# Weight buffering, start-up load order and event placement, and first-tile folds in a DLRM tower

A Trainium2 kernel in raw Bass, reviewed for correctness before it was run.

## The reference

~~~python
import numpy as np
import jax
import jax.numpy as jnp
def _softmax(x, axis=-1):
    return jax.nn.softmax(x, axis=axis)
def _gelu(x):
    return jax.nn.gelu(x, approximate=True)
def _silu(x):
    return jax.nn.silu(x)
def _sigmoid(x):
    return jax.nn.sigmoid(x)
def _layernorm(x, axis=-1, eps=1e-05):
    m = jnp.mean(x, axis=axis, keepdims=True)
    v = jnp.var(x, axis=axis, keepdims=True)
    return (x - m) / jnp.sqrt(v + eps)
def _scatter_add(tgt, idx, src, axis=0):
    return tgt.at[idx].add(src)
def _segment_sum(src, seg, n):
    return jax.ops.segment_sum(src, seg, n)
kernel_name = 'mk_dlrm_tower_d1_rec_r8_a99a77'
def setup_inputs(seed: int=0):
    np.random.seed(seed)
    _w = jnp.asarray
    def _rec_inputs():
        import jax
        import jax.numpy as jnp
        _tk = jax.random.key(seed)
        dense_ctx = jax.random.normal(jax.random.fold_in(_tk, 190), (2048, 16), jnp.float32)
        ids = jnp.stack([jax.random.randint(jax.random.fold_in(_tk, 200 + f), (2048,), 0, v, jnp.int32) for f, v in enumerate([125000, 1000, 1000, 1000, 12500, 1250, 12500, 1250, 1250, 1000, 1000, 125000, 12500, 125000, 12500, 1000, 1000, 12500, 12500, 12500, 1250, 12500, 1000, 1000, 1250, 1000, 1000, 1000, 1250, 1250, 1250, 1000])], axis=1)
        tbl_0 = 0.05 * jax.random.normal(jax.random.fold_in(_tk, 500 + 0), (125000, 64), jnp.float32)
        tbl_1 = 0.05 * jax.random.normal(jax.random.fold_in(_tk, 500 + 1), (1000, 64), jnp.float32)
        tbl_2 = 0.05 * jax.random.normal(jax.random.fold_in(_tk, 500 + 2), (1000, 64), jnp.float32)
        tbl_3 = 0.05 * jax.random.normal(jax.random.fold_in(_tk, 500 + 3), (1000, 64), jnp.float32)
        tbl_4 = 0.05 * jax.random.normal(jax.random.fold_in(_tk, 500 + 4), (12500, 64), jnp.float32)
        tbl_5 = 0.05 * jax.random.normal(jax.random.fold_in(_tk, 500 + 5), (1250, 64), jnp.float32)
        tbl_6 = 0.05 * jax.random.normal(jax.random.fold_in(_tk, 500 + 6), (12500, 64), jnp.float32)
        tbl_7 = 0.05 * jax.random.normal(jax.random.fold_in(_tk, 500 + 7), (1250, 64), jnp.float32)
        tbl_8 = 0.05 * jax.random.normal(jax.random.fold_in(_tk, 500 + 8), (1250, 64), jnp.float32)
        tbl_9 = 0.05 * jax.random.normal(jax.random.fold_in(_tk, 500 + 9), (1000, 64), jnp.float32)
        tbl_10 = 0.05 * jax.random.normal(jax.random.fold_in(_tk, 500 + 10), (1000, 64), jnp.float32)
        tbl_11 = 0.05 * jax.random.normal(jax.random.fold_in(_tk, 500 + 11), (125000, 64), jnp.float32)
        tbl_12 = 0.05 * jax.random.normal(jax.random.fold_in(_tk, 500 + 12), (12500, 64), jnp.float32)
        tbl_13 = 0.05 * jax.random.normal(jax.random.fold_in(_tk, 500 + 13), (125000, 64), jnp.float32)
        tbl_14 = 0.05 * jax.random.normal(jax.random.fold_in(_tk, 500 + 14), (12500, 64), jnp.float32)
        tbl_15 = 0.05 * jax.random.normal(jax.random.fold_in(_tk, 500 + 15), (1000, 64), jnp.float32)
        tbl_16 = 0.05 * jax.random.normal(jax.random.fold_in(_tk, 500 + 16), (1000, 64), jnp.float32)
        tbl_17 = 0.05 * jax.random.normal(jax.random.fold_in(_tk, 500 + 17), (12500, 64), jnp.float32)
        tbl_18 = 0.05 * jax.random.normal(jax.random.fold_in(_tk, 500 + 18), (12500, 64), jnp.float32)
        tbl_19 = 0.05 * jax.random.normal(jax.random.fold_in(_tk, 500 + 19), (12500, 64), jnp.float32)
        tbl_20 = 0.05 * jax.random.normal(jax.random.fold_in(_tk, 500 + 20), (1250, 64), jnp.float32)
        tbl_21 = 0.05 * jax.random.normal(jax.random.fold_in(_tk, 500 + 21), (12500, 64), jnp.float32)
        tbl_22 = 0.05 * jax.random.normal(jax.random.fold_in(_tk, 500 + 22), (1000, 64), jnp.float32)
        tbl_23 = 0.05 * jax.random.normal(jax.random.fold_in(_tk, 500 + 23), (1000, 64), jnp.float32)
        tbl_24 = 0.05 * jax.random.normal(jax.random.fold_in(_tk, 500 + 24), (1250, 64), jnp.float32)
        tbl_25 = 0.05 * jax.random.normal(jax.random.fold_in(_tk, 500 + 25), (1000, 64), jnp.float32)
        tbl_26 = 0.05 * jax.random.normal(jax.random.fold_in(_tk, 500 + 26), (1000, 64), jnp.float32)
        tbl_27 = 0.05 * jax.random.normal(jax.random.fold_in(_tk, 500 + 27), (1000, 64), jnp.float32)
        tbl_28 = 0.05 * jax.random.normal(jax.random.fold_in(_tk, 500 + 28), (1250, 64), jnp.float32)
        tbl_29 = 0.05 * jax.random.normal(jax.random.fold_in(_tk, 500 + 29), (1250, 64), jnp.float32)
        tbl_30 = 0.05 * jax.random.normal(jax.random.fold_in(_tk, 500 + 30), (1250, 64), jnp.float32)
        tbl_31 = 0.05 * jax.random.normal(jax.random.fold_in(_tk, 500 + 31), (1000, 64), jnp.float32)
        _rk = jax.random.fold_in(_tk, 7)
        W_top1 = 0.0441942 * jax.random.normal(jax.random.fold_in(_tk, 801), (512, 512), jnp.float32)
        W_top2 = 0.0441942 * jax.random.normal(jax.random.fold_in(_tk, 802), (512, 256), jnp.float32)
        W_top3 = 0.0625 * jax.random.normal(jax.random.fold_in(_tk, 803), (256, 1), jnp.float32)
        b_top1 = jnp.zeros((512,), jnp.float32)
        b_top2 = jnp.zeros((256,), jnp.float32)
        return (dense_ctx, ids, tbl_0, tbl_1, tbl_2, tbl_3, tbl_4, tbl_5, tbl_6, tbl_7, tbl_8, tbl_9, tbl_10, tbl_11, tbl_12, tbl_13, tbl_14, tbl_15, tbl_16, tbl_17, tbl_18, tbl_19, tbl_20, tbl_21, tbl_22, tbl_23, tbl_24, tbl_25, tbl_26, tbl_27, tbl_28, tbl_29, tbl_30, tbl_31, W_top1, b_top1, W_top2, b_top2, W_top3)
    dense_ctx, ids, tbl_0, tbl_1, tbl_2, tbl_3, tbl_4, tbl_5, tbl_6, tbl_7, tbl_8, tbl_9, tbl_10, tbl_11, tbl_12, tbl_13, tbl_14, tbl_15, tbl_16, tbl_17, tbl_18, tbl_19, tbl_20, tbl_21, tbl_22, tbl_23, tbl_24, tbl_25, tbl_26, tbl_27, tbl_28, tbl_29, tbl_30, tbl_31, W_top1, b_top1, W_top2, b_top2, W_top3 = _rec_inputs()
    def _L0_rec_setup():
        import jax, jax.numpy as jnp
        import numpy as np
        FIELDS = 32
        EMBED = 64
        BATCH = 1024
        PAIR = FIELDS * (FIELDS - 1) // 2
        def _pair_ids(fields):
            pairs = np.array([(i, j) for i in range(fields - 1) for j in range(i + 1, fields)], dtype=np.int32)
            return (jnp.asarray(pairs[:, 0]), jnp.asarray(pairs[:, 1]))
        key = jax.random.key(seed)
        k1, k2 = jax.random.split(key)
        inputs = jax.random.normal(k1, (BATCH, FIELDS, EMBED), dtype=jnp.float32)
        w = 0.05 * jax.random.normal(k2, (PAIR, EMBED, EMBED), dtype=jnp.float32)
        return {'inputs': inputs, 'w': w}
    _L0_rec_all = _L0_rec_setup()
    _L0_rec_in = {k: v for k, v in _L0_rec_all.items() if k in ('w',)}
    del _L0_rec_all
    return {'dense_ctx': dense_ctx, 'ids': ids, 'tbl_0': tbl_0, 'tbl_1': tbl_1, 'tbl_2': tbl_2, 'tbl_3': tbl_3, 'tbl_4': tbl_4, 'tbl_5': tbl_5, 'tbl_6': tbl_6, 'tbl_7': tbl_7, 'tbl_8': tbl_8, 'tbl_9': tbl_9, 'tbl_10': tbl_10, 'tbl_11': tbl_11, 'tbl_12': tbl_12, 'tbl_13': tbl_13, 'tbl_14': tbl_14, 'tbl_15': tbl_15, 'tbl_16': tbl_16, 'tbl_17': tbl_17, 'tbl_18': tbl_18, 'tbl_19': tbl_19, 'tbl_20': tbl_20, 'tbl_21': tbl_21, 'tbl_22': tbl_22, 'tbl_23': tbl_23, 'tbl_24': tbl_24, 'tbl_25': tbl_25, 'tbl_26': tbl_26, 'tbl_27': tbl_27, 'tbl_28': tbl_28, 'tbl_29': tbl_29, 'tbl_30': tbl_30, 'tbl_31': tbl_31, 'W_top1': W_top1, 'b_top1': b_top1, 'W_top2': W_top2, 'b_top2': b_top2, 'W_top3': W_top3, 'L0_rec_w': _L0_rec_in['w']}
def reference(dense_ctx, ids, tbl_0, tbl_1, tbl_2, tbl_3, tbl_4, tbl_5, tbl_6, tbl_7, tbl_8, tbl_9, tbl_10, tbl_11, tbl_12, tbl_13, tbl_14, tbl_15, tbl_16, tbl_17, tbl_18, tbl_19, tbl_20, tbl_21, tbl_22, tbl_23, tbl_24, tbl_25, tbl_26, tbl_27, tbl_28, tbl_29, tbl_30, tbl_31, W_top1, b_top1, W_top2, b_top2, W_top3, L0_rec_w):
    import jax
    import jax.numpy as jnp
    def _L0_rec_ref(inputs, w):
        import jax, jax.numpy as jnp
        import numpy as np
        FIELDS = 32
        EMBED = 64
        BATCH = 1024
        PAIR = FIELDS * (FIELDS - 1) // 2
        def _pair_ids(fields):
            pairs = np.array([(i, j) for i in range(fields - 1) for j in range(i + 1, fields)], dtype=np.int32)
            return (jnp.asarray(pairs[:, 0]), jnp.asarray(pairs[:, 1]))
        ids_x, ids_y = _pair_ids(FIELDS)
        p = inputs[:, ids_x, :]
        q = inputs[:, ids_y, :]
        pw = jnp.einsum('bpi,pij->bpj', p, w)
        out = jnp.einsum('bpj,bpj->bp', pw, q)
        return out
    e = jnp.stack([tbl_0[ids[:, 0]], tbl_1[ids[:, 1]], tbl_2[ids[:, 2]], tbl_3[ids[:, 3]], tbl_4[ids[:, 4]], tbl_5[ids[:, 5]], tbl_6[ids[:, 6]], tbl_7[ids[:, 7]], tbl_8[ids[:, 8]], tbl_9[ids[:, 9]], tbl_10[ids[:, 10]], tbl_11[ids[:, 11]], tbl_12[ids[:, 12]], tbl_13[ids[:, 13]], tbl_14[ids[:, 14]], tbl_15[ids[:, 15]], tbl_16[ids[:, 16]], tbl_17[ids[:, 17]], tbl_18[ids[:, 18]], tbl_19[ids[:, 19]], tbl_20[ids[:, 20]], tbl_21[ids[:, 21]], tbl_22[ids[:, 22]], tbl_23[ids[:, 23]], tbl_24[ids[:, 24]], tbl_25[ids[:, 25]], tbl_26[ids[:, 26]], tbl_27[ids[:, 27]], tbl_28[ids[:, 28]], tbl_29[ids[:, 29]], tbl_30[ids[:, 30]], tbl_31[ids[:, 31]]], axis=1)
    z = _L0_rec_ref(e, L0_rec_w)
    z = z.reshape(z.shape[0], -1)
    h = jnp.concatenate([z, dense_ctx], axis=1)
    h = jnp.maximum(h @ W_top1 + b_top1, 0.0)
    h = jnp.maximum(h @ W_top2 + b_top2, 0.0)
    y = h @ W_top3
    return y
_drawn_inputs = setup_inputs
def setup_inputs(seed=0):
    import zlib
    import numpy as np
    out = dict(_drawn_inputs(seed))
    spreads = {'b_top1': (0.0, 0.1), 'b_top2': (0.0, 0.1)}
    factors = {'tbl_0': 6.305,
     'tbl_1': 5.962,
     'tbl_2': 5.844,
     'tbl_3': 5.538,
     'tbl_4': 4.872,
     'tbl_5': 6.279,
     'tbl_6': 5.496,
     'tbl_7': 4.922,
     'tbl_8': 5.735,
     'tbl_9': 5.592,
     'tbl_10': 5.69,
     'tbl_11': 5.374,
     'tbl_12': 5.344,
     'tbl_13': 5.157,
     'tbl_14': 5.902,
     'tbl_15': 5.59,
     'tbl_16': 5.172,
     'tbl_17': 5.959,
     'tbl_18': 5.068,
     'tbl_19': 5.357,
     'tbl_20': 5.117,
     'tbl_21': 5.738,
     'tbl_22': 5.961,
     'tbl_23': 5.823,
     'tbl_24': 5.973,
     'tbl_25': 5.197,
     'tbl_26': 5.745,
     'tbl_27': 5.66,
     'tbl_28': 5.843,
     'tbl_29': 5.661,
     'tbl_30': 5.509,
     'tbl_31': 6.114}
    for name, (base, spread) in spreads.items():
        noise = np.random.default_rng([zlib.crc32(name.encode()), seed]).standard_normal(out[name].shape)
        drawn = base * np.exp(spread * noise) if base else spread * noise
        out[name] = jnp.asarray(drawn.astype(out[name].dtype))
    for name, factor in factors.items():
        out[name] = (out[name] * factor).astype(out[name].dtype)
    return out
~~~

## The kernel before

This version passed the check below.

~~~python
from contextlib import ExitStack
import concourse.bass as bass
from concourse import mybir
BATCH, FIELDS, EMBED, CTX = 2048, 32, 64, 16
HID1, HID2 = 512, 256
P = 128
TILE = 512
TILES = BATCH // TILE
SUBS = TILE // P
DUOS, QUADS = FIELDS // 2, FIELDS // 4
PART, BLOCK = EMBED // 2, 32
PAIRS = FIELDS * (FIELDS - 1) // 2
KTILES = 4
MLP_STEPS = HID1 // P + HID2 // P + 1
def pair_index(i, j):
    i, j = min(i, j), max(i, j)
    return i * (FIELDS - 1) - i * (i - 1) // 2 + j - i - 1
def order_groups():
    low = []
    for m in range(13, 1, -1):
        low += [(m, q) for q in range(QUADS - 1, m // 2, -1)]
    low += [(m, q) for q in range(QUADS - 1, 0, -1) for m in (1, 0)]
    groups = [("low", low[k:k + 2]) for k in range(0, len(low), 2)]
    for at, q in ((2, 7), (7, 5), (18, 3), (29, 1)):
        groups.insert(at, ("star", (q, q - 1)))
    return groups
GROUPS = order_groups()
NGROUP = len(GROUPS)
SLOTS4 = 4
def star_units(qa, qb):
    a, b = [4 * qa + k for k in range(4)], [4 * qb + k for k in range(4)]
    return [((a[2], (a[0], a[1])), (a[1], (a[0], a[3]))),
            ((b[0], (b[2], b[3])), (b[1], (b[0], b[3]))),
            ((b[2], (b[1], b[3])), (a[3], (a[0], a[2])))]
UNITS = [(g, p) for g in range(NGROUP) for p in range(4 if GROUPS[g][0] == "low" else 3)]
NUNIT = len(UNITS)
FIRST = [min((u for u, (g, _) in enumerate(UNITS) if g == k), default=NUNIT) for k in range(NGROUP + 1)]
ROUNDS = [(t, g) for t in range(TILES) for g in range(NGROUP)]
def unit0(G):
    t, g = divmod(G, NGROUP)
    return NUNIT * t + FIRST[g]
def sources(u):
    g, p = UNITS[u]
    kind, what = GROUPS[g]
    if kind == "low":
        return (what[p % 2][0],)
    return tuple(side[0] // 2 for side in star_units(*what)[p])
def duos_needed(u):
    g, p = UNITS[u]
    kind, what = GROUPS[g]
    if kind == "low":
        m, q = what[p % 2]
        return (m, 2 * q, 2 * q + 1)
    return tuple({f // 2 for s, fs in star_units(*what)[p] for f in (s, *fs)})
def quad_of(u):
    g, p = UNITS[u]
    return GROUPS[g][1][p % 2][1] if GROUPS[g][0] == "low" else None
ALL_UNITS = range(NUNIT)
FIRST_DUO = [min(u for u in ALL_UNITS if m in duos_needed(u)) for m in range(DUOS)]
FIRST_SOURCE = [min(u for u in ALL_UNITS if m in sources(u)) for m in range(DUOS)]
FINAL_DUO = [max(u for u in ALL_UNITS if m in (sources(u) if GROUPS[UNITS[u][0]][0] == "low" else duos_needed(u))) for m in range(DUOS)]
FIRST_QUAD = [min((u for u in ALL_UNITS if quad_of(u) == q), default=-1) for q in range(QUADS)]
FINAL_QUAD = [max((u for u in ALL_UNITS if quad_of(u) == q), default=-1) for q in range(QUADS)]
STARS = [g for g in range(NGROUP) if GROUPS[g][0] == "star"]
STAR_GROUP = {GROUPS[g][1][0]: g for g in STARS}
FINAL_STAR = {q: FIRST[g] + 2 for q, g in STAR_GROUP.items()}
ROUNDS_KT = NGROUP // KTILES
W_SLOTS, W_PART = 64, 8
W_PARTS = W_SLOTS // W_PART
PARTS_TILE = NGROUP * SLOTS4 // W_PART
MAIN = 3
P_ROUNDS = 4
PAST = 3
E_SLOTS, MIX_SLOTS = 8, 4
Q_SLOTS = 8
G_SLOTS = 6
COMPARED = (13, 12, 11)
CHUNK = 125
TABLE_ROWS = {26: 1000, 27: 1000, 24: 1250, 25: 1000, 22: 1000, 23: 1000}
OH_PAIRS = 4
CHUNKS = {f: n // CHUNK for f, n in TABLE_ROWS.items()}
COMPARED_FIELDS = [2 * m + x for m in COMPARED for x in range(2)]
MOST_CHUNKS = max(CHUNKS.values())
IOTA = {}
for _n in sorted(set(CHUNKS.values())):
    IOTA[_n] = sum(IOTA_N for IOTA_N in IOTA)
OH_STEPS = [(m, k, [x for x in range(2) if k < CHUNKS[2 * m + x]]) for m in COMPARED
            for k in range(max(CHUNKS[2 * m], CHUNKS[2 * m + 1]))]
OH_MADE = [sum(len(OH_STEPS[j][2]) for j in range(i + 1)) for i in range(len(OH_STEPS))]
ARRIVE = (13, 15, 12, 14, 11, *range(10, -1, -1))
def foldable(g):
    return GROUPS[g][0] == "low"
MLP_AT = (6, 10, 14, 18, 22, 26, 30)
V_FOLDS = sorted((t, g - 1) for t in range(1, TILES) for g in MLP_AT if foldable(g - 1))
UNFOLDED = {0: range(24), 1: (11, 27), 2: (11, 27), 3: (11, 27, 30, 31)}
FOLDS = [(t, g) for t, g in ROUNDS if foldable(g) and g not in UNFOLDED[t] and (t, g) not in V_FOLDS]
def z_row(rr, p, x, n, star):
    return 32 * (2 * (p % 2) + x) + 4 * rr + n + (2 if star and p >= 2 else 0)
def w1_rows():
    rows = [0] * (KTILES * P)
    ctx = 0
    for g, (kind, what) in enumerate(GROUPS):
        kt, rr = divmod(g, ROUNDS_KT)
        if kind == "low":
            for p, (m, q) in enumerate(what):
                for x in range(2):
                    for n in range(4):
                        rows[kt * P + z_row(rr, p, x, n, False)] = pair_index(2 * m + x, 4 * q + n)
        else:
            for p, unit in enumerate(star_units(*what)):
                for x, (s, fs) in enumerate(unit):
                    for n, f in enumerate(fs):
                        rows[kt * P + z_row(rr, p, x, n, True)] = pair_index(s, f)
            for x in range(2):
                for n in range(2):
                    rows[kt * P + z_row(rr, 3, x, n, True)] = PAIRS + ctx
                    ctx += 1
    return rows
DUO_AT = (-9, -7, -5, -3, -1, 1, 3, 5, 7, 9, 11, 13, 15, 17, 19, 21)
def order_events():
    due = {}
    def put(n, event):
        due.setdefault(n, []).append(event)
    for t in range(TILES):
        at, last = {}, 0
        for m in ARRIVE if t == 0 else range(DUOS - 1, -1, -1):
            j = DUOS - 1 - m
            if t == 0:
                n = max(min(FIRST_DUO[m] - 1, unit0(DUO_AT[j] + 1) if j > 12 else NUNIT), 0)
            else:
                n = min(unit0(NGROUP * t + DUO_AT[j]), NUNIT * t + FIRST_DUO[m])
            at[m] = last = max(n, last)
            put(at[m], ("duo", t, m))
        for q in range(QUADS - 1, -1, -1):
            g = STAR_GROUP[q if q % 2 else q + 1]
            put(max(unit0(max(NGROUP * t + g - 2 - q % 2, 0)), at[2 * q], at[2 * q + 1]), ("mix", t, q))
        if t:
            for n, g in enumerate(MLP_AT):
                put(unit0(NGROUP * t + g), ("mlp", t - 1, n))
    ev = []
    for G, (t, g) in enumerate(ROUNDS):
        for u in range(FIRST[g], FIRST[g + 1]):
            ev += due.get(NUNIT * t + u, [])
            ev.append(("unit", t, u))
        ev.append(("end", t, g))
        if G >= PAST:
            pt, pg = ROUNDS[G - PAST]
            ev.append(("reduce", pt, pg))
            if pg % ROUNDS_KT == ROUNDS_KT - 1:
                ev.append(("z", pt, pg // ROUNDS_KT))
    ev += [("reduce", *ROUNDS[-k]) for k in range(PAST, 0, -1)] + [("z", TILES - 1, KTILES - 1)]
    return ev + [("mlp", TILES - 1, n) for n in range(MLP_STEPS)]
EVENTS = order_events()
EVICTED, X_FREE, MIXED, TRANSPOSED, KEPT = {}, {}, {}, {}, {}
_x = 0
for _e in EVENTS:
    if _e[0] in ("duo", "mlp"):
        EVICTED[_e] = len(EVICTED) + 1
        X_FREE[_e] = _x
        if _e[0] == "mlp" or _e[1] or _e[2] not in COMPARED:
            _x = EVICTED[_e]
    if _e[0] == "duo":
        TRANSPOSED[_e[1:]] = len(TRANSPOSED) + 1
        if _e[2] > 1:
            KEPT[_e[1:]] = len(KEPT) + 1
    elif _e[0] == "mix":
        MIXED[_e] = len(MIXED) + 1
GATHERED_DUOS = [_e[1:] for _e in EVENTS if _e[0] == "duo" and (_e[1] or _e[2] not in COMPARED)]
RING = {duo: n for n, duo in enumerate(GATHERED_DUOS)}
DUO_GATHERS = 2 * SUBS
FREE_ROUNDS, FREE_GATHERS, PACE, LEAD = 20, 128, 0.67, 3
PASSES, DUOS_DUE, DUE, NEEDED = 0, 0, [], []
for _kind, _t, _n in EVENTS:
    if _kind == "end":
        DUE.append(PASSES)
        NEEDED.append(DUO_GATHERS * DUOS_DUE)
    DUOS_DUE += _kind == "duo" and (_t, _n) in RING
    PASSES += {"unit": 1, "reduce": 2.3 - ((_t, _n) in FOLDS or (_t, _n) in V_FOLDS), "mlp": 4.2 if _n < MLP_STEPS - 1 else 2.2,
               "duo": 0.8}.get(_kind, 0)
def gathers_before(G):
    folds = len([1 for t, g in FOLDS if FREE_ROUNDS <= NGROUP * t + g < G])
    return max(FREE_GATHERS + int(PACE * (DUE[G] - DUE[FREE_ROUNDS])) - folds, NEEDED[min(G + LEAD, NGROUP * TILES - 1)])
def dlrm_tower(nc, const, ids, ids_c, wsrc, w1, w2, w3, b1, b2, ctx_t, tables, out):
    F32, I32 = mybir.dt.float32, mybir.dt.int32
    ALU, ACT = mybir.AluOpType, mybir.ActivationFunctionType
    LOW, UP = slice(0, EMBED), slice(EMBED, P)
    with ExitStack() as stack:
        def sb(name, shape, dt=F32):
            return stack.enter_context(nc.sbuf_tensor(name, shape, dt))
        def sem(name):
            return stack.enter_context(nc.semaphore(name))
        const_sb = sb("const_sb", [P, const.shape[1]])
        ident = const_sb[:, 0:P]
        sel_duo = const_sb[:, P:P + 62]
        sel_quad = const_sb[:, P + 62:P + 122]
        idx = sb("idx", [P, TILES, FIELDS * SUBS], I32)
        emb = sb("emb", [P, G_SLOTS, SUBS, P])
        e_t = sb("e_t", [P, E_SLOTS + MIX_SLOTS, TILE])
        quad_t = sb("quad_t", [P, Q_SLOTS, 2, TILE])
        w_sb = sb("w_sb", [P, W_SLOTS, P])
        prod = sb("prod", [P, 8 * P_ROUNDS, TILE])
        z_sb = sb("z_sb", [P, 2, KTILES, TILE])
        h1 = sb("h1", [P, HID1 // P, TILE])
        h2 = sb("h2", [P, HID2 // P, TILE])
        w1_sb = sb("w1_sb", [P, KTILES, HID1])
        w2_sb = sb("w2_sb", [P, HID1 // P, HID2])
        w3_sb = sb("w3_sb", [P, HID2 // P])
        b1_sb = sb("b1_sb", [P, HID1 // P])
        b2_sb = sb("b2_sb", [P, HID2 // P])
        main_ps = stack.enter_context(nc.psum_tensor("main_ps", [P, 2 * MAIN, TILE], F32))
        z_ps = stack.enter_context(nc.psum_tensor("z_ps", [P, TILE], F32))
        x_ps = stack.enter_context(nc.psum_tensor("x_ps", [P, TILE], F32))
        const_in = sem("const_in")
        mlp_in = sem("mlp_in")
        ctx_in = [sem("ctx_in"), sem("ctx_in_last")]
        idx_in = [sem("idx_first"), sem("idx_rest")]
        compare_in = [sem(f"compare_in{m}") for m in COMPARED]
        w_in = [sem(f"w_in{k}") for k in range(W_PARTS)]
        gathered = [sem(f"gathered{s}") for s in range(G_SLOTS)]
        hot_made = sem("hot_made")
        hot_used = sem("hot_used")
        transposed = sem("transposed")
        kept = sem("kept")
        evicted = sem("evicted")
        mixed = sem("mixed")
        mains = sem("mains")
        products = sem("products")
        dma_folded = [sem(f"dma_folded{k}") for k in range(4)]
        v_folded = sem("v_folded")
        reduced = sem("reduced")
        z_out = sem("z_out")
        mlp_ps = sem("mlp_ps")
        y_out = sem("y_out")
        block = stack.enter_context(nc.Block())
        def e_slot(m):
            return (DUOS - 1 - m) % E_SLOTS
        def e_duo(m):
            return e_t[:, e_slot(m), :]
        def two_of_e(first, second):
            flat = e_t[:, :, :].rearrange("p s n -> p (s n)")
            return bass.AP(e_t, TILE * first, [list(flat.ap[0]), [TILE * (second - first), 2], [1, TILE]])
        def star_operand(qa, qb, p):
            if p == 0:
                return two_of_e(e_slot(2 * qa), E_SLOTS)
            if p == 1:
                return two_of_e(e_slot(2 * qb + 1), E_SLOTS + 1)
            return two_of_e(E_SLOTS + 2, E_SLOTS + 3)
        def quad_slot(t, q):
            return ((QUADS - 1) * t + QUADS - 1 - q) % Q_SLOTS
        def mlp_bank(t, n):
            return main_ps[:, n, :] if t == TILES - 1 and n < 2 * MAIN else x_ps[:, :]
        def duo_bank(t, m):
            if t or m not in COMPARED:
                return x_ps[:, :]
            i = COMPARED.index(m)
            return main_ps[:, 2 * MAIN - 2 + i, :] if i < 2 else z_ps[:, :]
        def prod_tile(G, p, x):
            return 8 * (G % P_ROUNDS) + 2 * p + x
        z_flat = z_sb[:, :, :, :].rearrange("p a k n -> p (a k n)")
        h1_flat, h2_flat = h1[:, :, :].rearrange("p k n -> p (k n)"), h2[:, :, :].rearrange("p k n -> p (k n)")
        homes = {26: (h1_flat, 0), 27: (h1_flat, 512), 25: (h1_flat, 1024), 22: (h1_flat, 1536), 23: (h2_flat, 0),
                 24: (z_flat, TILE * len(COMPARED_FIELDS))}
        def table(f):
            home, at = homes[f]
            return home[0:CHUNK, at:at + EMBED * CHUNKS[f]]
        def compared_ids(f):
            i = COMPARED_FIELDS.index(f)
            return z_flat[:, TILE * i:TILE * i + TILE].bitcast(I32)
        def hot(i, x):
            return prod[0:CHUNK, 8 * (P_ROUNDS - 1) + 2 * (i % OH_PAIRS) + x, :]
        @block.gpsimd
        def _(pool):
            pool.wait_ge(idx_in[0], 16)
            pool.nop(nofuse=True)
            def gather(n, k):
                t, m = GATHERED_DUOS[n]
                if k == 0 and t and GATHERED_DUOS[n - 1][0] == 0:
                    pool.wait_ge(idx_in[1], 16)
                    pool.nop(nofuse=True)
                if k == 0 and n >= G_SLOTS:
                    pool.wait_ge(transposed, TRANSPOSED[GATHERED_DUOS[n - G_SLOTS]])
                    pool.nop(nofuse=True)
                odd, s = divmod(k, SUBS)
                f = 2 * m + odd
                pool.indirect_dma_start(
                    out=emb[:, n % G_SLOTS, s, odd * EMBED:(odd + 1) * EMBED], out_offset=None,
                    in_=tables[f], in_offset=bass.IndirectOffsetOnAxis(
                        ap=idx[:, t, f * SUBS + s:f * SUBS + s + 1], axis=0),
                ).then_inc(gathered[n % G_SLOTS], 16)
            def fold(t, g):
                n = FOLDS.index((t, g))
                s = prod_tile(NGROUP * t + g, 0, 0)
                pool.wait_ge(products, unit0(NGROUP * t + g + 1))
                pool.nop(nofuse=True)
                pool.dma_start(prod[:, s:s + 4, :].rearrange("p a n -> p (a n)"), prod[:, s + 4:s + 8, :].rearrange("p a n -> p (a n)"),
                               accum_op=ALU.add).then_inc(dma_folded[n % 4], 16)
            todo = [(n, k) for n in range(len(GATHERED_DUOS)) for k in range(DUO_GATHERS)]
            total, seen = len(todo), 0
            for kind, t, n in EVENTS:
                if kind == "duo" and (t, n) in RING:
                    while todo and todo[0][0] <= RING[t, n]:
                        gather(*todo.pop(0))
                    seen = RING[t, n] + 1
                elif kind == "end":
                    room = len([k for k in todo if k[0] < seen + G_SLOTS])
                    if NGROUP * t + n >= FREE_ROUNDS:
                        room = min(room, gathers_before(NGROUP * t + n) - (total - len(todo)))
                    for _ in range(room):
                        gather(*todo.pop(0))
                    if (t, n) in FOLDS:
                        fold(t, n)
            for s in range(G_SLOTS):
                pool.wait_ge(gathered[s], 16 * DUO_GATHERS * len([n for n in range(len(GATHERED_DUOS)) if n % G_SLOTS == s]))
        @block.sync
        def _(sp):
            def load_weights(n):
                if n >= W_PARTS:
                    t, k = divmod(n - W_PARTS, PARTS_TILE)
                    sp.wait_ge(mains, unit0(NGROUP * t + 2 * k + 2))
                a, s = W_PART * (n % PARTS_TILE), W_PART * (n % W_PARTS)
                sp.dma_start(w_sb[:, s:s + W_PART, :], wsrc[:, a:a + W_PART, :]).then_inc(w_in[n % W_PARTS], 16)
            def load_compared(i):
                m = COMPARED[i]
                at = TILE * COMPARED_FIELDS.index(2 * m)
                sp.dma_start(z_flat[:, at:at + 2 * TILE].bitcast(I32), ids_c[i:i + 1, :].partition_broadcast(P)).then_inc(compare_in[i], 16)
                for f in (2 * m, 2 * m + 1):
                    sp.dma_start(table(f), tables[f].rearrange("(p k) e -> p (k e)", p=CHUNK)).then_inc(compare_in[i], 16)
            sp.dma_start(idx[:, 0, :], ids[:, 0, :]).then_inc(idx_in[0], 16)
            sp.dma_start(const_sb[:, :], const).then_inc(const_in, 16)
            load_compared(0)
            load_compared(1)
            load_weights(0)
            load_compared(2)
            sp.wait_ge(gathered[0], 16 * DUO_GATHERS)
            for n in range(1, W_PARTS):
                load_weights(n)
            sp.dma_start(idx[:, 1:, :], ids[:, 1:, :]).then_inc(idx_in[1], 16)
            for dst, src in ((w1_sb, w1), (w2_sb, w2)):
                sp.dma_start(dst[:, :, :], src).then_inc(mlp_in, 16)
            for dst, src in ((w3_sb, w3), (b1_sb, b1), (b2_sb, b2)):
                sp.dma_start(dst[:, :], src).then_inc(mlp_in, 16)
            for kind, t, n in EVENTS:
                if kind == "end":
                    part = PARTS_TILE * t + n // 2 + W_PARTS
                    if n % 2 and part < PARTS_TILE * TILES:
                        load_weights(part)
                elif kind == "z":
                    for i, g in enumerate(STARS):
                        kt, rr = divmod(g, ROUNDS_KT)
                        if kt != n:
                            continue
                        sp.wait_ge(z_out, KTILES * t + n + 1)
                        for x in range(2):
                            row, f = z_row(rr, 3, x, 0, True), 4 * i + 2 * x
                            sp.dma_start(z_sb[row:row + 2, t % 2, n, :], ctx_t[f:f + 2, t * TILE:(t + 1) * TILE]).then_inc(ctx_in[n == KTILES - 1], 16)
                elif kind == "mlp" and n == MLP_STEPS - 1:
                    sp.wait_ge(evicted, EVICTED["mlp", t, n])
                    sp.dma_start(out[:, t * TILE:(t + 1) * TILE], h1[0:1, 0, :]).then_inc(y_out, 16)
            sp.wait_ge(y_out, 16 * TILES)
        @block.tensor
        def _(pe):
            def transpose_duo(t, m):
                n = RING[t, m]
                pe.wait_ge(gathered[n % G_SLOTS], 16 * DUO_GATHERS * (n // G_SLOTS + 1))
                if X_FREE["duo", t, m]:
                    pe.wait_ge(evicted, X_FREE["duo", t, m])
                for s in range(SUBS):
                    last = nc.tensor.transpose(x_ps[:, s * P:(s + 1) * P], emb[:, n % G_SLOTS, s, :], ident)
                last.then_inc(transposed, 1)
            def select_duo(m):
                pe.wait_ge(compare_in[COMPARED.index(m)], 3 * 16)
                bank = duo_bank(0, m)
                mine = [i for i, step in enumerate(OH_STEPS) if step[0] == m]
                for i in mine:
                    _, k, xs = OH_STEPS[i]
                    pe.wait_ge(hot_made, OH_MADE[i])
                    for x in xs:
                        f = 2 * m + x
                        last = nc.tensor.matmul(bank[EMBED * x:EMBED * x + EMBED, :], table(f)[:, EMBED * k:EMBED * k + EMBED], hot(i, x),
                                                start=(k == 0), stop=(k == CHUNKS[f] - 1))
                    last.then_inc(hot_used, 1)
                pe.wait_ge(hot_used, mine[-1] + 1)
                pe.nop(nofuse=True).then_inc(transposed, 1)
            def main_products(t, u):
                n = NUNIT * t + u
                g, p = UNITS[u]
                for d in range(DUOS - 1, -1, -1):
                    if FIRST_SOURCE[d] == u:
                        if d > 1:
                            pe.wait_ge(kept, KEPT[t, d])
                        else:
                            pe.wait_ge(evicted, EVICTED["duo", t, d])
                if g % 2 == 0 and p == 0:
                    part = PARTS_TILE * t + g // 2
                    pe.wait_ge(w_in[part % W_PARTS], 16 * (part // W_PARTS + 1))
                if n >= MAIN:
                    pe.wait_ge(products, n - MAIN + 1)
                elif n == MAIN - 1:
                    pe.wait_ge(evicted, max(EVICTED["duo", 0, m] for m in COMPARED[:2]))
                slot, w = 2 * (n % MAIN), (NGROUP * SLOTS4 * t + SLOTS4 * g + p) % W_SLOTS
                kind, what = GROUPS[g]
                if kind == "low":
                    low = up = what[p % 2][0]
                else:
                    low, up = (side[0] // 2 for side in star_units(*what)[p])
                nc.tensor.matmul(main_ps[:, slot, :], w_sb[LOW, w, :], e_duo(low)[LOW, :], start=True, stop=True)
                nc.tensor.matmul(main_ps[:, slot + 1, :], w_sb[UP, w, :], e_duo(up)[UP, :], start=True, stop=True).then_inc(mains, 1)
            def reduce_round(t, g):
                G = NGROUP * t + g
                kt, rr = divmod(g, ROUNDS_KT)
                if rr == 0 and KTILES * t + kt > 0:
                    pe.wait_ge(z_out, KTILES * t + kt)
                elif rr == 0:
                    pe.wait_ge(evicted, EVICTED["duo", 0, COMPARED[2]])
                pe.wait_ge(products, unit0(G + 1))
                star = GROUPS[g][0] == "star"
                if (t, g) in V_FOLDS:
                    pe.wait_ge(v_folded, V_FOLDS.index((t, g)) + 1)
                    units = 2
                elif (t, g) in FOLDS:
                    n = FOLDS.index((t, g))
                    pe.wait_ge(dma_folded[n % 4], 16 * (n // 4 + 1))
                    units = 2
                else:
                    units = 3 if star else 4
                for p in range(units):
                    if star:
                        s = 2 * rr + (p >= 2)
                        lhs = sel_duo[:, 30 - 2 * s:62 - 2 * s]
                    else:
                        lhs = sel_quad[:, 28 - 4 * rr:60 - 4 * rr]
                    for x in range(2):
                        q = 2 * (p % 2) + x
                        last = nc.tensor.matmul(z_ps[32 * q:32 * q + 32, :], lhs, prod[:, prod_tile(G, p, x), :], start=(rr == 0 and p < 2),
                                                stop=(rr == ROUNDS_KT - 1 and p + 2 >= units))
                last.then_inc(reduced, 1)
            def mlp(t, n):
                bank = mlp_bank(t, n)
                if t == 0 and n == 0:
                    pe.wait_ge(mlp_in, 5 * 16)
                pe.wait_ge(evicted, EVICTED["mlp", t, 0] - 1 if t == TILES - 1 and n else X_FREE["mlp", t, n])
                if t == TILES - 1:
                    pe.wait_ge(products, NUNIT * TILES)
                depth = HID2 // P if n == MLP_STEPS - 1 else KTILES
                for k in range(depth):
                    if n < HID1 // P:
                        if n == 0 and k in (0, KTILES - 1):
                            pe.wait_ge(z_out, KTILES * (t + 1) - (k == 0))
                            rows = len([g for g in STARS if (g // ROUNDS_KT == KTILES - 1) == (k == KTILES - 1)])
                            pe.wait_ge(ctx_in[k == KTILES - 1], 16 * 2 * rows * (t + 1))
                        lhs, rhs, dst = w1_sb[:, k, n * P:(n + 1) * P], z_sb[:, t % 2, k, :], bank
                    elif n < MLP_STEPS - 1:
                        m = n - HID1 // P
                        if m == 0:
                            pe.wait_ge(evicted, EVICTED["mlp", t, k])
                        lhs, rhs, dst = w2_sb[:, k, m * P:(m + 1) * P], h1[:, k, :], bank
                    else:
                        pe.wait_ge(evicted, EVICTED["mlp", t, HID1 // P + k])
                        lhs, rhs, dst = w3_sb[:, k:k + 1], h2[:, k, :], bank[0:1, :]
                    last = nc.tensor.matmul(dst, lhs, rhs, start=(k == 0), stop=(k == depth - 1))
                last.then_inc(mlp_ps, 1)
            pe.wait_ge(const_in, 16)
            for kind, t, n in EVENTS:
                if kind == "duo" and (t, n) in RING:
                    transpose_duo(t, n)
                elif kind == "duo":
                    select_duo(n)
                elif kind == "unit":
                    main_products(t, n)
                elif kind == "reduce":
                    reduce_round(t, n)
                elif kind == "mlp":
                    mlp(t, n)
        @block.vector
        def _(dve):
            def compare_duo(m):
                if m == COMPARED[0]:
                    dve.wait_ge(const_in, 16)
                dve.wait_ge(compare_in[COMPARED.index(m)], 3 * 16)
                for i, (d, k, xs) in enumerate(OH_STEPS):
                    if d != m:
                        continue
                    if i >= OH_PAIRS:
                        dve.wait_ge(hot_used, i - OH_PAIRS + 1)
                    for x in xs:
                        f = 2 * m + x
                        at = P + 122 + IOTA[CHUNKS[f]] + k
                        nc.vector.tensor_scalar(hot(i, x), compared_ids(f)[0:CHUNK, :], const_sb[0:CHUNK, at:at + 1], None, ALU.is_equal)\
                          .then_inc(hot_made, 1)
            def product(t, u):
                n = NUNIT * t + u
                g, p = UNITS[u]
                G = NGROUP * t + g
                kind, what = GROUPS[g]
                dve.wait_ge(mains, n + 1)
                if p == 0 and G >= P_ROUNDS:
                    dve.wait_ge(reduced, G - P_ROUNDS + 1)
                elif p == 0 and G == P_ROUNDS - 1:
                    dve.wait_ge(hot_used, len(OH_STEPS))
                if kind == "star":
                    if p == 0:
                        dve.wait_ge(mixed, MIXED["mix", t, what[1]])
                    e_q = star_operand(*what, p)
                else:
                    q = what[p % 2][1]
                    if FIRST_QUAD[q] == u:
                        dve.wait_ge(evicted, max(EVICTED["duo", t, 2 * q], EVICTED["duo", t, 2 * q + 1]))
                    e_q = quad_t[:, quad_slot(t, q), p // 2:p // 2 + 1, :].to_broadcast([P, 2, TILE])
                slot, s = 2 * (n % MAIN), prod_tile(G, p, 0)
                nc.vector.tensor_tensor(prod[:, s:s + 2, :], main_ps[:, slot:slot + 2, :], e_q, ALU.mult).then_inc(products, 1)
                if (t, g) in V_FOLDS and p == 3:
                    dve.wait_ge(products, n + 1)
                    s = prod_tile(G, 0, 0)
                    nc.vector.tensor_tensor(prod[:, s:s + 4, :], prod[:, s:s + 4, :], prod[:, s + 4:s + 8, :], ALU.add).then_inc(v_folded, 1)
            for kind, t, n in EVENTS:
                if kind == "duo" and (t, n) not in RING:
                    compare_duo(n)
                elif kind == "unit":
                    product(t, n)
        @block.scalar
        def _(act):
            def keep_duo(t, m):
                act.wait_ge(transposed, TRANSPOSED[t, m])
                if DUOS - 1 - m >= E_SLOTS:
                    act.wait_ge(products, NUNIT * t + FINAL_DUO[m + E_SLOTS] + 1)
                elif t:
                    act.wait_ge(products, NUNIT * (t - 1) + FINAL_DUO[m - E_SLOTS] + 1)
                bank = duo_bank(t, m)
                last = nc.scalar.activation(e_duo(m), bank, ACT.Copy)
                q = m // 2
                if m > 1:
                    last.then_inc(kept, 1)
                    gone, r = divmod((QUADS - 1) * t + QUADS - 1 - q - Q_SLOTS, QUADS - 1)
                    if gone >= 0 and m % 2:
                        act.wait_ge(products, NUNIT * gone + FINAL_QUAD[QUADS - 1 - r] + 1)
                    for h in range(2):
                        for x in range(2):
                            rows, to = EMBED * x + PART * h, EMBED * (m % 2) + BLOCK * x
                            last = nc.scalar.activation(quad_t[to:to + BLOCK, quad_slot(t, q), h, :], bank[rows:rows + PART, :], ACT.Copy)
                last.then_inc(evicted, 1)
            def mix_quad(t, q):
                first, pair = q % 2 == 1, q if q % 2 else q + 1
                act.wait_ge(evicted, max(EVICTED["duo", t, 2 * q], EVICTED["duo", t, 2 * q + 1]))
                if pair < QUADS - 1:
                    act.wait_ge(products, NUNIT * t + FINAL_STAR[pair + 2] + 1)
                elif t:
                    act.wait_ge(products, NUNIT * (t - 1) + FINAL_STAR[1] + 1)
                a, b = e_duo(2 * q), e_duo(2 * q + 1)
                one, other = (0, 3) if first else (1, 2)
                one, other = e_t[:, E_SLOTS + one, :], e_t[:, E_SLOTS + other, :]
                nc.scalar.activation(one[LOW, :], a[LOW, :], ACT.Copy)
                nc.scalar.activation(one[UP, :], b[UP, :], ACT.Copy)
                if first:
                    nc.scalar.activation(other[LOW, :], a[LOW, :], ACT.Copy)
                    last = nc.scalar.activation(other[UP, :], b[LOW, :], ACT.Copy)
                else:
                    nc.scalar.activation(other[LOW, :], a[UP, :], ACT.Copy)
                    last = nc.scalar.activation(other[UP, :], b[UP, :], ACT.Copy)
                last.then_inc(mixed, 1)
            def z_tile(t, kt):
                act.wait_ge(reduced, NGROUP * t + ROUNDS_KT * (kt + 1))
                if kt == 0 and t > 1:
                    act.wait_ge(mlp_ps, MLP_STEPS * (t - 2) + HID1 // P)
                nc.scalar.activation(z_sb[:, t % 2, kt, :], z_ps[:, :], ACT.Copy).then_inc(z_out, 1)
            def mlp(t, n):
                if t == 0 and n == 0:
                    act.wait_ge(mlp_in, 5 * 16)
                if t > 0 and n == 0:
                    act.wait_ge(y_out, 16 * t)
                act.wait_ge(mlp_ps, MLP_STEPS * t + n + 1)
                bank = mlp_bank(t, n)
                if n < HID1 // P:
                    ins = nc.scalar.activation(h1[:, n, :], bank, ACT.Relu, bias=b1_sb[:, n:n + 1])
                elif n < MLP_STEPS - 1:
                    m = n - HID1 // P
                    ins = nc.scalar.activation(h2[:, m, :], bank, ACT.Relu, bias=b2_sb[:, m:m + 1])
                else:
                    ins = nc.scalar.activation(h1[0:1, 0, :], bank[0:1, :], ACT.Copy)
                ins.then_inc(evicted, 1)
            for kind, t, n in EVENTS:
                if kind == "duo":
                    keep_duo(t, n)
                elif kind == "mix":
                    mix_quad(t, n)
                elif kind == "z":
                    z_tile(t, n)
                elif kind == "mlp":
                    mlp(t, n)
def kernel(**inputs):
    import numpy as np
    import concourse.bacc as bacc
    from concourse.bass_utils import run_bass_kernel_spmd
    nc = bacc.Bacc("TRN2", target_bir_lowering=False, num_devices=1)
    a = {k: np.asarray(v) for k, v in inputs.items()}
    const = np.zeros((P, P + 122 + sum(IOTA_N for IOTA_N in IOTA)), np.float32)
    const[:, :P] = np.eye(P, dtype=np.float32)
    const[:EMBED, P + 30] = 1
    const[EMBED:, P + 31] = 1
    for n in range(4):
        const[BLOCK * n:BLOCK * n + BLOCK, P + 62 + 28 + n] = 1
    for n, at in IOTA.items():
        const[:, P + 122 + at:P + 122 + at + n] = np.arange(P)[:, None] * n + np.arange(n)
    pair = a["L0_rec_w"]
    def between(s, f):
        return pair[pair_index(s, f)] if s < f else pair[pair_index(s, f)].T
    w = np.zeros((P, NGROUP * SLOTS4, P), np.float32)
    for u, (g, p) in enumerate(UNITS):
        kind, what = GROUPS[g]
        if kind == "low":
            (m, q), h = what[p % 2], PART * (p // 2)
            for x in range(2):
                for n in range(4):
                    w[EMBED * x:EMBED * x + EMBED, SLOTS4 * g + p, BLOCK * n:BLOCK * n + BLOCK] = between(2 * m + x, 4 * q + n)[:, h:h + PART]
        else:
            for x, (s, fs) in enumerate(star_units(*what)[p]):
                for n, f in enumerate(fs):
                    w[EMBED * x:EMBED * x + EMBED, SLOTS4 * g + p, EMBED * n:EMBED * n + EMBED] = between(s, f)
    arrays = {
        "const": const,
        "ids": a["ids"].reshape(TILES, SUBS, P, FIELDS).transpose(2, 0, 3, 1).reshape(P, TILES, FIELDS * SUBS),
        "ids_c": np.stack([a["ids"][:TILE, 2 * m:2 * m + 2].T.reshape(2 * TILE) for m in COMPARED]),
        "w": w,
        "w1": a["W_top1"][w1_rows()].reshape(KTILES, P, HID1).transpose(1, 0, 2),
        "w2": a["W_top2"].reshape(HID1 // P, P, HID2).transpose(1, 0, 2),
        "w3": a["W_top3"].reshape(HID2 // P, P).T,
        "b1": a["b_top1"].reshape(HID1 // P, P).T,
        "b2": a["b_top2"].reshape(HID2 // P, P).T,
        "ctx": a["dense_ctx"].T,
    }
    for f in range(FIELDS):
        arrays[f"tbl_{f}"] = a[f"tbl_{f}"]
    arrays = {f"in_{k}": np.ascontiguousarray(v) for k, v in arrays.items()}
    ap = {k: nc.dram_tensor(k, v.shape, mybir.dt.from_np(v.dtype), kind="ExternalInput").ap()
          for k, v in arrays.items()}
    out = nc.dram_tensor("out_y", (1, BATCH), mybir.dt.float32, kind="ExternalOutput").ap()
    dlrm_tower(nc, ap["in_const"], ap["in_ids"], ap["in_ids_c"], ap["in_w"], ap["in_w1"], ap["in_w2"], ap["in_w3"], ap["in_b1"],
               ap["in_b2"], ap["in_ctx"], [ap[f"in_tbl_{f}"] for f in range(FIELDS)], out)
    r = run_bass_kernel_spmd(nc, [arrays], core_ids=[0])
    return r.results[0]["out_y"].reshape(BATCH, 1)
~~~

## The change

The 64 weight slots are split so that the first five parts of each batch tile's weights are loaded once and stay, while the other eleven pass through a ring of three places. At start-up the ids, tables, iota columns and selector constants get separate semaphores, so each engine waits only for what it reads. All three compared duos are built before the first product unit. Vector-engine folds are added in batch tile 0 to take reduction matmuls off the tensor engine.

~~~diff
--- before.py
+++ after.py
@@ -64,11 +64,11 @@
 STARS = [g for g in range(NGROUP) if GROUPS[g][0] == "star"]
 STAR_GROUP = {GROUPS[g][1][0]: g for g in STARS}
 FINAL_STAR = {q: FIRST[g] + 2 for q, g in STAR_GROUP.items()}
 ROUNDS_KT = NGROUP // KTILES
-W_SLOTS, W_PART = 64, 8
-W_PARTS = W_SLOTS // W_PART
+W_PART, W_STAY, W_RING = 8, 5, 3
 PARTS_TILE = NGROUP * SLOTS4 // W_PART
+PASSING = [(t, k) for t in range(TILES) for k in range(W_STAY, PARTS_TILE)]
 MAIN = 3
 P_ROUNDS = 4
 PAST = 3
 E_SLOTS, MIX_SLOTS = 8, 4
@@ -90,9 +90,9 @@
 ARRIVE = (13, 15, 12, 14, 11, *range(10, -1, -1))
 def foldable(g):
     return GROUPS[g][0] == "low"
 MLP_AT = (6, 10, 14, 18, 22, 26, 30)
-V_FOLDS = sorted((t, g - 1) for t in range(1, TILES) for g in MLP_AT if foldable(g - 1))
+V_FOLDS = sorted([(t, g - 1) for t in range(1, TILES) for g in MLP_AT if foldable(g - 1)] + [(0, g) for g in range(6, 24, 3) if foldable(g)])
 UNFOLDED = {0: range(24), 1: (11, 27), 2: (11, 27), 3: (11, 27, 30, 31)}
 FOLDS = [(t, g) for t, g in ROUNDS if foldable(g) and g not in UNFOLDED[t] and (t, g) not in V_FOLDS]
 def z_row(rr, p, x, n, star):
     return 32 * (2 * (p % 2) + x) + 4 * rr + n + (2 if star and p >= 2 else 0)
@@ -125,9 +125,9 @@
         at, last = {}, 0
         for m in ARRIVE if t == 0 else range(DUOS - 1, -1, -1):
             j = DUOS - 1 - m
             if t == 0:
-                n = max(min(FIRST_DUO[m] - 1, unit0(DUO_AT[j] + 1) if j > 12 else NUNIT), 0)
+                n = 0 if m in COMPARED else max(min(FIRST_DUO[m] - 1, unit0(DUO_AT[j] + 1) if j > 12 else NUNIT), 0)
             else:
                 n = min(unit0(NGROUP * t + DUO_AT[j]), NUNIT * t + FIRST_DUO[m])
             at[m] = last = max(n, last)
             put(at[m], ("duo", t, m))
@@ -196,9 +196,9 @@
         idx = sb("idx", [P, TILES, FIELDS * SUBS], I32)
         emb = sb("emb", [P, G_SLOTS, SUBS, P])
         e_t = sb("e_t", [P, E_SLOTS + MIX_SLOTS, TILE])
         quad_t = sb("quad_t", [P, Q_SLOTS, 2, TILE])
-        w_sb = sb("w_sb", [P, W_SLOTS, P])
+        w_sb = sb("w_sb", [P, (W_STAY + W_RING) * W_PART, P])
         prod = sb("prod", [P, 8 * P_ROUNDS, TILE])
         z_sb = sb("z_sb", [P, 2, KTILES, TILE])
         h1 = sb("h1", [P, HID1 // P, TILE])
         h2 = sb("h2", [P, HID2 // P, TILE])
@@ -214,9 +214,11 @@
         mlp_in = sem("mlp_in")
         ctx_in = [sem("ctx_in"), sem("ctx_in_last")]
         idx_in = [sem("idx_first"), sem("idx_rest")]
         compare_in = [sem(f"compare_in{m}") for m in COMPARED]
-        w_in = [sem(f"w_in{k}") for k in range(W_PARTS)]
+        table_in = [sem(f"table_in{m}") for m in COMPARED]
+        iota_in = sem("iota_in")
+        w_in = [sem(f"w_in{k}") for k in range(W_STAY + W_RING)]
         gathered = [sem(f"gathered{s}") for s in range(G_SLOTS)]
         hot_made = sem("hot_made")
         hot_used = sem("hot_used")
         transposed = sem("transposed")
@@ -312,39 +314,46 @@
             for s in range(G_SLOTS):
                 pool.wait_ge(gathered[s], 16 * DUO_GATHERS * len([n for n in range(len(GATHERED_DUOS)) if n % G_SLOTS == s]))
         @block.sync
         def _(sp):
-            def load_weights(n):
-                if n >= W_PARTS:
-                    t, k = divmod(n - W_PARTS, PARTS_TILE)
+            def load_part(k, place):
+                sp.dma_start(w_sb[:, W_PART * place:W_PART * place + W_PART, :], wsrc[:, W_PART * k:W_PART * k + W_PART, :])\
+                  .then_inc(w_in[place], 16)
+            def load_passing(n):
+                if n >= W_RING:
+                    t, k = PASSING[n - W_RING]
                     sp.wait_ge(mains, unit0(NGROUP * t + 2 * k + 2))
-                a, s = W_PART * (n % PARTS_TILE), W_PART * (n % W_PARTS)
-                sp.dma_start(w_sb[:, s:s + W_PART, :], wsrc[:, a:a + W_PART, :]).then_inc(w_in[n % W_PARTS], 16)
-            def load_compared(i):
-                m = COMPARED[i]
-                at = TILE * COMPARED_FIELDS.index(2 * m)
+                load_part(PASSING[n][1], W_STAY + n % W_RING)
+            def load_ids(i):
+                at = TILE * COMPARED_FIELDS.index(2 * COMPARED[i])
                 sp.dma_start(z_flat[:, at:at + 2 * TILE].bitcast(I32), ids_c[i:i + 1, :].partition_broadcast(P)).then_inc(compare_in[i], 16)
-                for f in (2 * m, 2 * m + 1):
-                    sp.dma_start(table(f), tables[f].rearrange("(p k) e -> p (k e)", p=CHUNK)).then_inc(compare_in[i], 16)
+            def load_tables(i):
+                for f in (2 * COMPARED[i], 2 * COMPARED[i] + 1):
+                    sp.dma_start(table(f), tables[f].rearrange("(p k) e -> p (k e)", p=CHUNK)).then_inc(table_in[i], 16)
             sp.dma_start(idx[:, 0, :], ids[:, 0, :]).then_inc(idx_in[0], 16)
-            sp.dma_start(const_sb[:, :], const).then_inc(const_in, 16)
-            load_compared(0)
-            load_compared(1)
-            load_weights(0)
-            load_compared(2)
+            load_ids(0)
+            sp.dma_start(const_sb[:, P + 122:], const[:, P + 122:]).then_inc(iota_in, 16)
+            load_tables(0)
+            load_ids(1)
+            sp.dma_start(const_sb[:, 0:P + 122], const[:, 0:P + 122]).then_inc(const_in, 16)
+            load_tables(1)
+            load_ids(2)
+            load_part(0, 0)
+            load_tables(2)
             sp.wait_ge(gathered[0], 16 * DUO_GATHERS)
-            for n in range(1, W_PARTS):
-                load_weights(n)
+            for k in range(1, W_STAY):
+                load_part(k, k)
+            for n in range(W_RING):
+                load_passing(n)
             sp.dma_start(idx[:, 1:, :], ids[:, 1:, :]).then_inc(idx_in[1], 16)
             for dst, src in ((w1_sb, w1), (w2_sb, w2)):
                 sp.dma_start(dst[:, :, :], src).then_inc(mlp_in, 16)
             for dst, src in ((w3_sb, w3), (b1_sb, b1), (b2_sb, b2)):
                 sp.dma_start(dst[:, :], src).then_inc(mlp_in, 16)
             for kind, t, n in EVENTS:
                 if kind == "end":
-                    part = PARTS_TILE * t + n // 2 + W_PARTS
-                    if n % 2 and part < PARTS_TILE * TILES:
-                        load_weights(part)
+                    if n % 2 and n // 2 >= W_STAY and PASSING.index((t, n // 2)) + W_RING < len(PASSING):
+                        load_passing(PASSING.index((t, n // 2)) + W_RING)
                 elif kind == "z":
                     for i, g in enumerate(STARS):
                         kt, rr = divmod(g, ROUNDS_KT)
                         if kt != n:
@@ -361,15 +370,17 @@
         def _(pe):
             def transpose_duo(t, m):
                 n = RING[t, m]
                 pe.wait_ge(gathered[n % G_SLOTS], 16 * DUO_GATHERS * (n // G_SLOTS + 1))
+                if n == 0:
+                    pe.wait_ge(const_in, 16)
                 if X_FREE["duo", t, m]:
                     pe.wait_ge(evicted, X_FREE["duo", t, m])
                 for s in range(SUBS):
                     last = nc.tensor.transpose(x_ps[:, s * P:(s + 1) * P], emb[:, n % G_SLOTS, s, :], ident)
                 last.then_inc(transposed, 1)
             def select_duo(m):
-                pe.wait_ge(compare_in[COMPARED.index(m)], 3 * 16)
+                pe.wait_ge(table_in[COMPARED.index(m)], 2 * 16)
                 bank = duo_bank(0, m)
                 mine = [i for i, step in enumerate(OH_STEPS) if step[0] == m]
                 for i in mine:
                     _, k, xs = OH_STEPS[i]
@@ -390,15 +401,21 @@
                             pe.wait_ge(kept, KEPT[t, d])
                         else:
                             pe.wait_ge(evicted, EVICTED["duo", t, d])
                 if g % 2 == 0 and p == 0:
-                    part = PARTS_TILE * t + g // 2
-                    pe.wait_ge(w_in[part % W_PARTS], 16 * (part // W_PARTS + 1))
+                    if g // 2 < W_STAY:
+                        pe.wait_ge(w_in[g // 2], 16)
+                    else:
+                        i = PASSING.index((t, g // 2))
+                        pe.wait_ge(w_in[W_STAY + i % W_RING], 16 * (i // W_RING + 1))
                 if n >= MAIN:
                     pe.wait_ge(products, n - MAIN + 1)
                 elif n == MAIN - 1:
                     pe.wait_ge(evicted, max(EVICTED["duo", 0, m] for m in COMPARED[:2]))
-                slot, w = 2 * (n % MAIN), (NGROUP * SLOTS4 * t + SLOTS4 * g + p) % W_SLOTS
+                slot, w = 2 * (n % MAIN), SLOTS4 * g + p
+                if g // 2 >= W_STAY:
+                    place = W_STAY + PASSING.index((t, g // 2)) % W_RING
+                    w = W_PART * place + SLOTS4 * (g % 2) + p
                 kind, what = GROUPS[g]
                 if kind == "low":
                     low = up = what[p % 2][0]
                 else:
@@ -458,9 +475,8 @@
                         pe.wait_ge(evicted, EVICTED["mlp", t, HID1 // P + k])
                         lhs, rhs, dst = w3_sb[:, k:k + 1], h2[:, k, :], bank[0:1, :]
                     last = nc.tensor.matmul(dst, lhs, rhs, start=(k == 0), stop=(k == depth - 1))
                 last.then_inc(mlp_ps, 1)
-            pe.wait_ge(const_in, 16)
             for kind, t, n in EVENTS:
                 if kind == "duo" and (t, n) in RING:
                     transpose_duo(t, n)
                 elif kind == "duo":
@@ -474,10 +490,10 @@
         @block.vector
         def _(dve):
             def compare_duo(m):
                 if m == COMPARED[0]:
-                    dve.wait_ge(const_in, 16)
-                dve.wait_ge(compare_in[COMPARED.index(m)], 3 * 16)
+                    dve.wait_ge(iota_in, 16)
+                dve.wait_ge(compare_in[COMPARED.index(m)], 16)
                 for i, (d, k, xs) in enumerate(OH_STEPS):
                     if d != m:
                         continue
                     if i >= OH_PAIRS:
~~~

## The check

The check is the build for the chip, then a run in the instruction-level simulator with its race detector on. The run must end, and the outputs must be finite and agree with the reference within bounds. The ways it can end:

A. it passes
B. a data race: two accesses to the same memory (SBUF, PSUM or DRAM) that nothing orders, a PSUM bank conflict among them
C. a semaphore race: a wait that different increments can meet, or an increment or clear that is not ordered with a wait and can change what the wait sees
D. deadlock or hang: instructions wait on each other for ever, whether the build finds the cycle, the simulator stops, or the run times out
E. NaN or inf turns up in an output or on the way
F. wrong values: finite, but they differ from the reference by more than the check allows
G. a read of memory that was never written or still holds another tile's data, or an access out of bounds
H. the build refuses the kernel: no space, an operand or instruction that the hardware rules do not allow, or a check of the builder such as low-precision accumulation
I. the chip stops the program with an error

## The review, before the run

The sizes are `NGROUP` = 32, with stars at groups 2, 7, 18 and 29. `NUNIT` = 28·4 + 4·3 = 124, and `PARTS_TILE` = 16 parts of two groups each.

**Weight ring (the place that deserves the least trust).**
- `PASSING` has 4·11 = 44 entries.
- Resident parts are groups 0–9 with `w = SLOTS4 * g + p` ≤ 39, which matches places 0–4. Ring slots are 40–63, indexed by `W_PART * place + SLOTS4 * (g % 2) + p`, the same layout that `load_part` writes.
- Load n+3 reuses load n's place and waits `mains >= unit0(NGROUP*t + 2*k + 2)`, so every matmul on the old part has finished. For k = 15 this rolls over to `NUNIT*(t+1)`, which is correct.
- The tensor engine waits `16 * (i // W_RING + 1)`. Load i+3 cannot start before part i is consumed, so two loads on one `w_in` never overlap.
- Loads 0–2 go out up front. Loads 3–43 go out at the end of entries 0–40, so none is skipped or repeated.

**Deadlock from the shorter lookahead.** The load for part i+3 is issued at the `end` event of part i, and its first reader comes about six groups later in `EVENTS`. The sync engine's other waits in the event loop (`z_out`, `evicted`) refer to the scalar engine's work at the same event, not to a later one, and every engine walks the same list. Across a tile boundary, (t,5) is loaded after (t-1,13). No cycle appears.

**Duo 11 moved from unit 3 to unit 0.**
- `due[0]` is now duos 13, 15, 12, 14, 11, then mix 7 and mix 6.
- `EVICTED`, `TRANSPOSED` and `KEPT` keep their numbers 1–5, since the next duo, 10, is still at unit 10.
- Duo 11 accumulates in `z_ps`. The first reduction still waits `EVICTED["duo", 0, COMPARED[2]]`.
- Duos 13 and 12 hold main banks 4 and 5. Unit 2 waits for both evictions.
- The vector engine now compares 13, 12, 11 before any product. Its `hot_used` waits need only `select_duo`, which needs no product and no mix.
- The hot tiles sit in round 3's product slots, and G = 3 still waits for all of `hot_used`.

**Split start-up semaphores.**
- `compare_in` gets one DMA and a wait of 16. `table_in` gets two and a wait of 32. `iota_in` gets one.
- The one-hot scalars are columns 250–267, exactly the `iota_in` slice. `ident` and the selectors are columns 0–249, under `const_in`.
- The tensor engine's `const_in` wait moved into `transpose_duo` at `n == 0`, which is duo 15. Only `select_duo(13)` runs earlier, and it reads tables and hot tiles only. Every selector use is later in program order.
- Later reuse of `z_sb`, `h1` and `h2` is ordered after these loads. The ids chain runs through the vector engine, `products`, `reduced` and the scalar engine. The table chain runs through the tensor engine to `reduced` or `mlp_ps`.

**New folds.**
- range(6, 24, 3) without star 18 gives groups 6, 9, 12, 15, 21, all inside `UNFOLDED[0]`, so `FOLDS` and the DMA fold counts do not change.
- `V_FOLDS` is sorted, so index + 1 equals the order of `v_folded` increments.
- Group 15 has rr = 7 with `units = 2`. Each quadrant gets its one remaining matmul with stop set.
- Reuse of the product slots still waits for `reduced`.

**Gather pacing.** `DUE` shifts slightly, so the allowance moves by about one gather. Gathers needed by a duo are still forced at its event, and slot reuse waits `transposed` from an earlier event.

**Space, numerics and leftovers.** `w_sb` is still 64 slots. There are about 44 semaphores. The fold only reorders fp32 sums. No use of `W_SLOTS`, `W_PARTS` or the old load functions remains. The 18-column constant load has a contiguous last dimension.

Chances: A 93%, B 2%, C 1%, D 1.5%, E 0.3%, F 1%, G 0.5%, H 0.5%, I 0.2%.

Forecast: A

## The result

The version passed the check. It also gave the right result on a Trainium2 chip.

## Why

The version passed the check and gave the right result on a Trainium2 chip. No run with a part left out is shown, so the reasons below come from the code. The slips described are all not run.

**Weight ring.** `PASSING` holds 4·11 = 44 entries. Loads 0–2 are issued up front. Load i+3 is issued at the `end` event of part i, for i = 0 to 40, which gives loads 3–43, each once.

Load i+3 reuses the place of part i. It first runs `sp.wait_ge(mains, unit0(NGROUP * t + 2 * k + 2))`, which is met only after both groups of part i have been multiplied. The tensor engine in turn waits `16 * (i // W_RING + 1)`. Load i+3 on the same `w_in` starts only after part i has been used, so no other load can help meet that count. Writing `2 * k + 1` there would have let the load overwrite the odd group's weights while they were still to be read.

The slot index `W_PART * place + SLOTS4 * (g % 2) + p` follows the layout that `load_part` writes. Resident groups 0–9 use slots 0–39. Keeping the old `% W_SLOTS` index would have read the wrong weights.

**New vector folds.** The added groups are 6, 9, 12, 15 and 21. Group 18 is a star with three units, and `if foldable(g)` removes it. Without that test its fold would never run, because `p == 3` never occurs there. Group 21's fold would then meet group 18's count, and the tensor engine would wait on `v_folded` for ever at group 21's reduction.

`sorted([...] + [...])` matters as well. There are 18 folds in tiles 1–3. Unsorted, (0, 6) would have index 18, and its reduction would wait for a count of 19. In event order the vector engine's fold of group 6 comes first and raises the count to 1. The tensor engine's reduction of group 6 follows the units of group 9 and would stay at its wait. The vector engine would then stop at group 10's `dve.wait_ge(mains, n + 1)`, because the tensor engine issues group 10's units after that reduction.

All five groups lie in `UNFOLDED[0]`, so `FOLDS` and the counts on `dma_folded` do not move.

**Start-up semaphores.** The two table DMAs share `table_in[i]`, and the wait is `2 * 16`, their full total. A wait of 16 would not show that either table had landed: the Trainium skill's "DMA: Bandwidth & Descriptors" says that early engine completions of one DMA can fill the count of another.

Of what these loads bring in, the vector engine reads only ids and the iota columns, which are 250–267 and are exactly the `iota_in` slice. The identity and selectors are columns 0–249. The tensor engine waits for `const_in` in `transpose_duo` at `n == 0`. That is duo 15, and only `select_duo(13)` precedes it, which reads neither identity nor selectors.

**Duo 11 built earlier.** It now stands at unit 0 in place of unit 3, still fifth in the eviction order. It accumulates in `z_ps`, and the first reduction waits `EVICTED["duo", 0, COMPARED[2]]`. Duos 13 and 12 use main banks 4 and 5, and unit 2 waits for both evictions.

The one-hot tiles lie in round 3's product slots. The first product there waits `hot_used` at `len(OH_STEPS)`, which is 26. Building the three duos needs no product, so putting them ahead of all products closes no cycle.

**Not settled.** The evidence does not show which of these waits actually held an engine back, or whether the change made the kernel faster.

## On a chip

A simulator pass leaves open the chip's real timing, such as the order in which the DMA engines finish. An overlap of engines on one PSUM bank and quadrant, which the Trainium skill's "PSUM — Partial Sum Buffer" says ends in an error status and wrong data, is among the conflicts that the check's race detector is there to report. Here the chip run came out right, which closes the question for that run only. This rests on that page and on the stated chip result.

## The review in hindsight

The forecast was right. The deciding step was the ring count: 44 entries, "Load n+3 reuses load n's place", and the finding that two loads on one `w_in` never overlap. For the ring, that closed the data race and the semaphore race together. The checks that `V_FOLDS` is sorted and that star 18 drops out closed two ways in which the new folds could have hung.

One detail was loose. The review says that the first reader of a newly issued part comes "about six groups later". Within a tile the load goes out at the end of group 2k+1 and is first read in group 2k+6, with four whole groups between. Across a tile boundary, from group 27 to group 10 of the next tile, there are fourteen. The order does not depend on this distance, so the conclusion stands.

## What to carry to other kernels

When a buffer is split into a resident part and a ring, check three things with numbers: the wait before a refill, the count that the reader waits for, and the slot index against the layout that the load writes. When one semaphore is split into several, list what each engine reads and find its first reader in program order; where several DMAs that can be in flight together still share a semaphore, wait for their full total. When entries join a list whose index serves as a semaphore count, check that the list order equals the order of the increments and that every entry really increments.
